# A change to a kernel

A Trainium2 kernel in raw Bass. Each change is traced through the code before it is run; then its result is given, and at the end why.

## The inputs

From the reference program:

~~~python
kernel_name = 'mk_audio_tower_d1_tok_audfeat256_8b3ab7'
~~~

The reference program's inputs, by name, type and shape:

~~~text
x: float32 [8, 3000, 256]
L0_tok_blur_kernel: float32 [3, 1, 256]
L0_attn_Wk: float32 [256, 256]
L0_attn_Wq: float32 [256, 256]
L0_attn_Wv: float32 [256, 256]
L0_attn_Wlr: float32 [256, 1]
L0_attn_blr: float32 [1]
L0_attn_Ws: float32 [2, 256, 256]
L0_attn_bs: float32 [2, 256]
L0_ffn_Wr: float32 [256, 8]
L0_ffn_br: float32 [8]
L0_ffn_W1: float32 [8, 256, 256]
L0_ffn_b1: float32 [8, 256]
L0_ffn_g1: float32 [8, 256]
L0_ffn_be1: float32 [8, 256]
L0_ffn_m1: float32 [8, 256]
L0_ffn_v1: float32 [8, 256]
L0_ffn_W2: float32 [8, 256, 256]
L0_ffn_b2: float32 [8, 256]
L0_ffn_g2: float32 [8, 256]
L0_ffn_be2: float32 [8, 256]
L0_ffn_m2: float32 [8, 256]
L0_ffn_v2: float32 [8, 256]
L0_ffn_Wo: float32 [8, 256, 256]
L0_ffn_bo: float32 [8, 256]
~~~

## The kernel

This version passes the check below. Parts that the changes do not touch are left out, as marked.

~~~python
from contextlib import ExitStack
import concourse.bass as bass
from concourse import mybir
F32 = mybir.dt.float32
F32R = mybir.dt.float32r
ALU = mybir.AluOpType
ACT = mybir.ActivationFunctionType
AX_X = mybir.AxisListType.X
B = 8
D = 256
KT = D // 128
TOK = 125
NJ = 12
TILES = B * NJ
TOKENS = NJ * TOK
CH = 4
CHUNKS = NJ // CH
E = 8
GRP = 4
NTOK = GRP * TOK
TP = TOK + 1
HI, LO = 0, 1
LR, WD, ADAM_EPS, MAX_ALR = 0.001, 0.01, 1e-8, 0.1
LN_EPS, BN_EPS = 1e-5, 1e-3
GRAD_SCALE = MAX_ALR * 2.0 / D
POOL, STATS, RSTD, NORM, X_T, LAYER0, LAYER1, BACK1, GRAD0 = -1, 1, 2, 3, 4, 5, 6, 7, 8
class Step:
    def __init__(self, b, t):
        self.b, self.t = b, t
    def has(self, lag):
        return not isinstance(self.b, int) or 0 <= NJ * self.b + self.t - lag < TILES
    def n(self, lag):
        return self.b * NJ + (self.t - lag + 1)
    def slot(self, lag, ring):
        return (self.t - lag) % ring
    def chunk(self, lag):
        return (self.t - lag) // CH
    def part(self, lag):
        return (self.t - lag) % CH
class Pace:
    def __init__(self, J, n):
        self.J, self.i = J, n
    def has(self, lag=0):
        return not isinstance(self.J, int) or 0 <= 16 * (self.J - 1) + self.i - lag < 16 * NJ
    def n(self, lag=0, per=1):
        return self.J * (16 * per) + per * (self.i - lag + 1 - 16)
    def expert(self, lag=0):
        return (self.i - lag) % E
    def group(self, lag=0):
        return (self.i - lag) // E % 2
    def tile(self, lag):
        b = self.i - lag
        return b if 0 <= b < B and not (isinstance(self.J, int) and self.J >= NJ) else None
    def m(self, b, per=1):
        return self.J * (B * per) + (b + 1) * per
    def has_m(self, b):
        return not isinstance(self.J, int) or self.J * B + b >= 0
def audio_tower(nc, x, blur, wk, wq, wv, wlr, blr, ws, bs, wr, br, w1, b1, g1, be1, m1, v1,
                w2, b2, g2, be2, m2, v2, wo, bo, out):
    h_dram = nc.dram_tensor("h_dram", (B, TOKENS, D), F32, kind="Internal").ap()
    q_dram = nc.dram_tensor("q_dram", (B, TOKENS, D), F32, kind="Internal").ap()
    with ExitStack() as keep:
        def sb_keep(name, shape, dt=F32):
            return keep.enter_context(nc.sbuf_tensor(name, shape, dt))
# ... lines 65 to 76 left out
        with ExitStack() as ex:
            def sb_ex(name, shape, dt=F32):
                return ex.enter_context(nc.sbuf_tensor(name, shape, dt))
# ... lines 80 to 82 left out
def gradient_sweep(nc, x, blur, wk, wq, wv, wlr, blr, ws, bs, norm1, norm2, h_dram, q_dram,
# ... lines 84 to 87 left out
    with ExitStack() as ctx:
        def sb(name, shape, dt=F32):
            return ctx.enter_context(nc.sbuf_tensor(name, shape, dt))
        def psum(name, shape):
            return ctx.enter_context(nc.psum_tensor(name, shape, F32))
        def sem(name):
            return ctx.enter_context(nc.semaphore(name))
# ... lines 95 to 117 left out
        hbuf = sb("hbuf", [TOK, CHUNKS, CH, D])
        qbuf = sb("qbuf", [TOK, 3, D])
        stats = sb("stats", [TOK, 2, 6])
        mv = sb("mv", [TOK, 2, 2])
# ... lines 122 to 130 left out
        x1 = sb("x1", [TOK, 2, D])
# ... lines 132 to 134 left out
        sg1 = sb("sg1", [TOK, 2, D])
        rate = sb("rate", [TOK, 4, 1])
        s1 = sb("s1", [TOK, 2, D])
# ... lines 138 to 153 left out
        p_v = psum("p_v", [128, 512])
        p_z1 = psum("p_z1", [128, 512])
# ... lines 156 to 170 left out
        tok_ops = sem("tok_ops")
        h_stored = [sem(f"h_stored{c}") for c in range(CHUNKS)]
        q_stored = [sem(f"q_stored{r}") for r in range(3)]
        stats_ready = sem("stats_ready")
        mv_ready = sem("mv_ready")
# ... lines 176 to 185 left out
        rate_ready = sem("rate_ready")
# ... lines 187 to 192 left out
        u_ready = sem("u_ready")
# ... lines 194 to 198 left out
        sg1_ready = sem("sg1_ready")
        s1_ready = sem("s1_ready")
        m1_ready = sem("m1_ready")
        f1_ready = sem("f1_ready")
        diff_ready = sem("diff_ready")
# ... lines 204 to 221 left out
        LOADS = 12
        TOK_OPS = 5
        def pool_slot(r):
            return 0 if r == 0 else 1 + (r - 1) % 8
        def gradient_steps(engine, step):
            for t in range(NJ):
                step(Step(0, t))
            with engine.Fori(1, B - 1) as b:
                for t in range(NJ):
                    step(Step(b, t))
            for t in range(NJ):
                step(Step(B - 1, t))
            for t in range(GRAD0):
                step(Step(B, t))
        with nc.Block() as block:
            @block.sync
            def _(sp):
                def load_rows(b, c):
                    one = slice(b, b + 1) if isinstance(b, int) else bass.ds(b, 1)
                    src = x_rows[one].rearrange("a p n -> p (a n)")
                    first, last = (8 * c + 2 if c else 0), min(8 * c + 10, 2 * NJ)
                    sp.dma_start(rows[:, first:last, :].rearrange("p r d -> p (r d)"),
                                 src[:, first * D:last * D]).then_inc(x_loaded[c], 16)
                    if c == CHUNKS - 1:
                        sp.dma_start(rows[0:TOK - 1, 2 * NJ:, :].rearrange("p r d -> p (r d)"),
                                     src[1:TOK, 0:2 * D]).then_inc(x_loaded[c], 16)
                        for r in (2 * NJ, 2 * NJ + 1):
                            sp.dma_start(rows[TOK - 1:TOK, r, :],
                                         src[TOK - 1:TOK, (2 * NJ - 1) * D:]).then_inc(x_loaded[c], 16)
# ... lines 251 to 269 left out
                def step(s):
                    b, t = s.b, s.t
                    if not isinstance(b, int) or b < B:
                        if not isinstance(b, int) or b < B - 1:
                            if t in (5, 9):
                                sp.wait_ge(pooled, s.n(0))
                                load_rows(b + 1, (t - 5) // CH)
                    if t == 0 and isinstance(b, int) and b == 0:
                        return
                    if t == 0 and (not isinstance(b, int) or b < B):
                        sp.wait_ge(pooled, s.n(1))
                        load_rows(b, CHUNKS - 1)
                    if s.has(STATS) and s.part(STATS) == CH - 1:
                        c = s.chunk(STATS)
                        sp.wait_ge(tok_ops, s.n(STATS) * TOK_OPS)
                        bb = b if c >= 0 else b - 1
                        one = slice(bb, bb + 1) if isinstance(bb, int) else bass.ds(bb, 1)
                        c = c % CHUNKS
                        sp.dma_start(h_tok[one].rearrange("a p n -> p (a n)")[:, c * CH * D:(c + 1) * CH * D],
                                     hbuf[:, c, :, :].rearrange("p u d -> p (u d)")).then_inc(h_stored[c], 16)
                    if s.has(LAYER0):
                        j = t - LAYER0
                        bb = b if j >= 0 else b - 1
                        one = slice(bb, bb + 1) if isinstance(bb, int) else bass.ds(bb, 1)
                        j = j % NJ
                        sp.wait_ge(q_copied, s.n(LAYER0))
                        sp.dma_start(q_tok[one].rearrange("a p n -> p (a n)")[:, j * D:(j + 1) * D],
                                     qbuf[:, j % 3, :]).then_inc(q_stored[j % 3], 16)
# ... lines 298 to 308 left out
            def _(po):
# ... lines 310 to 324 left out
                def tokenize(s):
# ... lines 326 to 331 left out
                    po.tensor_tensor(h, pool[:, pool_slot(2 * s.t), :], blur_w[:, 0, :],
                                     ALU.mult).then_inc(tok_ops, 1)
                    if s.has(1):
                        po.wait_ge(tok_ops, s.n(1) * TOK_OPS)
                    po.tensor_tensor(tap1[:, :], pool[:, pool_slot(2 * s.t + 1), :], blur_w[:, 1, :],
                                     ALU.mult).then_inc(tok_ops, 1)
                    po.tensor_tensor(tap2[:, :], pool[:, pool_slot(2 * s.t + 2), :], last,
                                     ALU.mult).then_inc(tok_ops, 1)
                    po.wait_ge(tok_ops, s.n(0) * TOK_OPS - 3)
                    po.tensor_tensor(h, h, tap1[:, :], ALU.add).then_inc(tok_ops, 1)
                    po.wait_ge(tok_ops, s.n(0) * TOK_OPS - 1)
                    po.tensor_tensor(h, h, tap2[:, :], ALU.add).then_inc(tok_ops, 1)
                def step(s):
                    if s.has(RSTD):
                        k = s.slot(RSTD, 2)
                        po.wait_ge(mv_ready, s.n(RSTD))
                        po.tensor_tensor(var_eps[:, k, :], mv[:, k, 1:2], ln_eps[0:TOK, :],
                                         ALU.add).then_inc(eps_added, 1)
                        po.wait_ge(eps_added, s.n(RSTD))
                        if s.has(RSTD + 2):
                            po.wait_ge(xn_ready, s.n(RSTD + 2))
                        po.tensor_tensor(rstd[:, k, :], var_eps[:, k, :], minus_half[0:TOK, 0:1],
                                         ALU.pow).then_inc(rstd_ready, 1)
                    if s.has(GRAD0):
                        k = s.slot(GRAD0, 2)
                        po.wait_ge(dz0h_ready, s.n(GRAD0))
                        if s.has(GRAD0 + 2):
                            po.wait_ge(g0_added, s.n(GRAD0 + 2))
                        po.tensor_tensor(dz0s[:, k, LO, :], dz0[:, k, :], dz0s[:, k, HI, :],
                                         ALU.subtract).then_inc(dz0l_ready, 1)
                    if s.has(NORM):
                        k, r = s.slot(NORM, 2), s.slot(NORM, 6)
                        po.wait_ge(xh_ready, s.n(NORM))
                        po.tensor_tensor(xs[:, r, LO, :], xn[:, k, :], xs[:, r, HI, :],
                                         ALU.subtract).then_inc(xl_ready, 1)
                    if s.has(0):
                        tokenize(s)
                    if s.has(LAYER0):
                        k = s.slot(LAYER0, 2)
                        po.wait_ge(m0_ready, s.n(LAYER0))
                        if s.has(LAYER0 + 4):
                            po.wait_ge(dz0_ready, s.n(LAYER0 + 4))
                        po.tensor_tensor(f0[:, s.slot(LAYER0, 4), :], sg0[:, k, :], m0[:, k, :],
                                         ALU.subtract).then_inc(f0_ready, 1)
                gradient_steps(po, step)
                count = [0]
                def link(ins):
                    count[0] += 1
                    ins.then_inc(bn_done, 1)
                    po.wait_ge(bn_done, count[0])
# ... lines 382 to 392 left out
            def _(act):
                def step(s):
                    if s.has(LAYER1):
# ... lines 396 to 399 left out
                        nc.scalar.activation(sg1[:, k, :], p_z1[0:TOK, 0:D],
                                             ACT.Sigmoid).then_inc(sg1_ready, 1)
                    if s.has(X_T):
                        act.wait_ge(xt_filled, s.n(X_T))
                        if s.has(X_T + 3):
                            act.wait_ge(q_filled, s.n(X_T + 3))
                        nc.scalar.copy(x_t[:, s.slot(X_T, 3)].rearrange("p h k t -> p (h k t)"),
                                       p_t[:, 0:4 * TP]).then_inc(xt_ready, 1)
# ... lines 408 to 413 left out
                    if s.has(NORM):
                        act.wait_ge(xn_ready, s.n(NORM))
                        if s.has(NORM + 6):
                            act.wait_ge(g0_added, s.n(NORM + 6))
                        nc.scalar.copy(xs[:, s.slot(NORM, 6), HI, :],
                                       xn[:, s.slot(NORM, 2), :]).then_inc(xh_ready, 1)
                    if s.has(LAYER0):
                        act.wait_ge(v_filled, s.n(LAYER0))
                        if s.has(LAYER0 + 4):
                            act.wait_ge(back_ready, s.n(LAYER0 + 4))
                        nc.scalar.activation(rate[:, s.slot(LAYER0, 4), :], p_v[0:TOK, D:D + 1], ACT.Sigmoid,
                                             bias=rate_bias[:, :]).then_inc(rate_ready, 1)
                    if s.has(LAYER1):
                        k = s.slot(LAYER1, 2)
# ... lines 428 to 431 left out
                    if s.has(LAYER0):
                        k, r = s.slot(LAYER0, 2), s.slot(LAYER0, 3)
                        act.wait_ge(x1_ready, s.n(LAYER0))
                        if s.has(LAYER0 + 3):
                            act.wait_ge(g1_added, s.n(LAYER0 + 3))
                        nc.scalar.copy(x1s[:, r, HI, :], x1[:, k, :]).then_inc(x1h_ready, 1)
                    if s.has(LAYER0):
                        act.wait_ge(q_filled, s.n(LAYER0))
                        if s.has(LAYER0 + 3):
                            i3 = (s.t - LAYER0) // 3
                            act.wait_ge(q_stored[s.slot(LAYER0, 3)], s.b * 64 + 16 * i3)
                        nc.scalar.copy(qbuf[:, s.slot(LAYER0, 3), :], p_z1[0:TOK, D:2 * D]).then_inc(q_copied, 1)
                    if s.has(LAYER1):
                        act.wait_ge(dz1t_filled, s.n(LAYER1))
# ... lines 446 to 455 left out
                    if s.has(BACK1):
                        k = s.slot(BACK1, 2)
                        act.wait_ge(dz0_ready, s.n(BACK1))
                        if s.has(BACK1 + 2):
                            act.wait_ge(g0_added, s.n(BACK1 + 2))
                        nc.scalar.copy(dz0s[:, k, HI, :], dz0[:, k, :]).then_inc(dz0h_ready, 1)
                gradient_steps(act, step)
                act.wait_ge(par_filled, 1)
                nc.scalar.copy(par_t[:, :, :].rearrange("p i c -> p (i c)"),
                               p_v[:, 0:10 * KT * E]).then_inc(par_ready, 1)
            @block.vector
            def _(dve):
                count = [0]
                def link(ins, s=chain):
                    count[0] += 1
                    ins.then_inc(s, 1)
                    dve.wait_ge(s, count[0])
                def split(high, low, src):
                    link(nc.vector.tensor_copy(high, src))
                    link(nc.vector.tensor_tensor(low, src, high, ALU.subtract))
                def pool_rows(s):
                    t = s.slot(POOL, NJ)
                    c = t // CH
                    b = s.b if s.t - POOL < NJ else s.b + 1
                    dve.wait_ge(x_loaded[c], (b + 1) * (64 if c == CHUNKS - 1 else 16))
                    if s.has(POOL + 3):
                        dve.wait_ge(tok_ops, s.n(POOL + 3) * TOK_OPS)
                    first, last = (2 * t + 1 if t else 0), 2 * t + 3
                    at = pool_slot(first)
                    nc.vector.tensor_tensor(pool[:, at:at + last - first, :], rows[:, first:last, :],
                                            rows[:, first + 1:last + 1, :], ALU.max).then_inc(pooled, 1)
                pool_rows(Step(0, POOL))
                dve.wait_ge(loaded, 16 * LOADS)
                dve.wait_ge(consts, 2)
                link(nc.vector.tensor_copy(eye_r[:, :], eye[:, 0:TP]))
                for p in (0, 32):
                    link(nc.vector.memset(bias_on[p:p + 1, :].bitcast(F32), 1.0))
                dve.wait_ge(setup_t, 1)
                link(nc.vector.tensor_copy(wk_t[:, :, :].rearrange("p k n -> p (k n)"), p_kz[:, :]))
                dve.sem_inc(wk_t_done, 1)
                split(w_v[:, HI, :, 0:D], w_v[:, LO, :, 0:D], raw_v[:, :, :])
                split(w_v[:, HI, :, D:], w_v[:, LO, :, D:], raw_lr[:, :, :])
                split(w_kz[:, HI, :, 0:D], w_kz[:, LO, :, 0:D], raw_k[:, :, :])
                dve.wait_ge(kw0_filled, 1)
                split(w_kz[:, HI, :, D:], w_kz[:, LO, :, D:], p_z1[:, :].rearrange("p (k n) -> p k n", k=KT))
                split(w_q[:, HI], w_q[:, LO], raw_q[:, :, :])
                split(w_1[:, HI], w_1[:, LO], raw_w[:, 1])
                split(bias_h[:, :, :], bias_l[:, :, :], raw_b[:, :, :])
                link(nc.vector.tensor_copy(bias[0:1], bias_h[0:1]))
                link(nc.vector.tensor_copy(bias[32:33], bias_l[32:33]))
                split(w_1t[:, HI].rearrange("p k n -> p (k n)"), w_1t[:, LO].rearrange("p k n -> p (k n)"),
                      p_dx[:, :])
                dve.sem_inc(setup_v, 1)
                def step(s):
                    if s.has(LAYER1):
                        k = s.slot(LAYER1, 2)
                        dve.wait_ge(sg1_ready, s.n(LAYER1))
                        nc.vector.tensor_tensor(s1[:, k, :], p_z1[0:TOK, 0:D], sg1[:, k, :],
                                                ALU.mult).then_inc(s1_ready, 1)
                    if s.has(NORM):
                        k = s.slot(NORM, 2)
                        h = hbuf[:, s.chunk(NORM) % CHUNKS, s.part(NORM), :]
                        dve.wait_ge(rstd_ready, s.n(NORM))
                        if s.has(NORM + 2):
                            dve.wait_ge(xl_ready, s.n(NORM + 2))
                        nc.vector.tensor_scalar(xn[:, k, :], h, mv[:, k, 0:1], rstd[:, k, :],
                                                ALU.subtract, ALU.mult).then_inc(xn_ready, 1)
                    if s.has(LAYER1):
                        k = s.slot(LAYER1, 2)
                        dve.wait_ge(s1_ready, s.n(LAYER1))
                        nc.vector.scalar_tensor_tensor(out=m1[:, k, :], in0=sg1[:, k, :], scalar=1.0,
                                                       in1=s1[:, k, :], op0=ALU.subtract,
                                                       op1=ALU.mult).then_inc(m1_ready, 1)
                        nc.vector.tensor_tensor(diff[:, k, :], u[:, k, :], s1[:, k, :],
                                                ALU.add).then_inc(diff_ready, 1)
                        dve.wait_ge(m1_ready, s.n(LAYER1))
                        nc.vector.tensor_tensor(f1[:, k, :], sg1[:, k, :], m1[:, k, :],
                                                ALU.subtract).then_inc(f1_ready, 1)
                    if s.has(LAYER1):
                        k = s.slot(LAYER1, 2)
                        dve.wait_ge(f1_ready, s.n(LAYER1))
                        if s.has(LAYER1 + 2):
                            dve.wait_ge(dz1l_ready, s.n(LAYER1 + 2))
                        nc.vector.scalar_tensor_tensor(out=dz1[:, k, :], in0=diff[:, k, :],
                                                       scalar=rate[:, s.slot(LAYER1, 4), :],
                                                       in1=f1[:, k, :], op0=ALU.mult,
                                                       op1=ALU.mult).then_inc(dz1_ready, 1)
                    if s.has(LAYER0):
                        k = s.slot(LAYER0, 2)
                        dve.wait_ge(sg0_ready, s.n(LAYER0))
                        nc.vector.tensor_tensor(s0[:, k, :], p_kz[0:TOK, D:2 * D], sg0[:, k, :],
                                                ALU.mult).then_inc(s0_ready, 1)
                    if s.has(LAYER1):
                        k = s.slot(LAYER1, 2)
                        dve.wait_ge(dz1h_ready, s.n(LAYER1))
                        nc.vector.tensor_tensor(dz1s[:, k, LO, :], dz1[:, k, :], dz1s[:, k, HI, :],
                                                ALU.subtract).then_inc(dz1l_ready, 1)
                    if s.has(LAYER0):
                        k = s.slot(LAYER0, 2)
                        dve.wait_ge(s0_ready, s.n(LAYER0))
                        if s.has(LAYER0 + 2):
                            dve.wait_ge(x1h_ready, s.n(LAYER0 + 2))
                        nc.vector.tensor_tensor(x1[:, k, :], p_kz[0:TOK, 0:D], s0[:, k, :],
                                                ALU.add).then_inc(x1_ready, 1)
                        nc.vector.scalar_tensor_tensor(out=m0[:, k, :], in0=sg0[:, k, :], scalar=1.0,
                                                       in1=s0[:, k, :], op0=ALU.subtract,
                                                       op1=ALU.mult).then_inc(m0_ready, 1)
                    if s.has(STATS):
                        h = hbuf[:, s.chunk(STATS) % CHUNKS, s.part(STATS), :]
                        dve.wait_ge(tok_ops, s.n(STATS) * TOK_OPS)
                        nc.vector.bn_stats(stats[:, s.slot(STATS, 2), :], h).then_inc(stats_ready, 1)
                    if s.has(LAYER0):
                        k = s.slot(LAYER0, 2)
                        dve.wait_ge(x1h_ready, s.n(LAYER0))
                        r = s.slot(LAYER0, 3)
                        nc.vector.tensor_tensor(x1s[:, r, LO, :], x1[:, k, :], x1s[:, r, HI, :],
                                                ALU.subtract).then_inc(x1l_ready, 1)
                    if s.has(STATS):
                        dve.wait_ge(stats_ready, s.n(STATS))
                    if s.has(POOL):
                        pool_rows(s)
                    if s.has(STATS):
                        k = s.slot(STATS, 2)
                        nc.vector.bn_aggr(mv[:, k, :], stats[:, k, :]).then_inc(mv_ready, 1)
                    if s.has(BACK1):
                        k = s.slot(BACK1, 2)
                        dve.wait_ge(dx_filled, s.n(BACK1))
                        nc.vector.scalar_tensor_tensor(out=back[:, k, :], in0=diff[:, k, :],
                                                       scalar=rate[:, s.slot(BACK1, 4), :],
                                                       in1=p_dx[0:TOK, 0:D],
                                                       op0=ALU.mult, op1=ALU.add).then_inc(back_ready, 1)
                    if s.has(LAYER0):
                        k = s.slot(LAYER0, 2)
                        dve.wait_ge(rate_ready, s.n(LAYER0))
                        nc.vector.tensor_tensor(u[:, k, :], x1[:, k, :], p_v[0:TOK, 0:D],
                                                ALU.subtract).then_inc(u_ready, 1)
                    if s.has(BACK1):
                        k = s.slot(BACK1, 2)
                        dve.wait_ge(back_ready, s.n(BACK1))
                        dve.wait_ge(f0_ready, s.n(BACK1))
                        if s.has(BACK1 + 2):
                            dve.wait_ge(dz0l_ready, s.n(BACK1 + 2))
                        nc.vector.tensor_tensor(dz0[:, k, :], back[:, k, :], f0[:, s.slot(BACK1, 4), :],
                                                ALU.mult).then_inc(dz0_ready, 1)
                gradient_steps(dve, step)
                count[0] = 0
                A = adam_v
                dve.wait_ge(g0_added, TILES)
                link(nc.vector.tensor_copy(g0_raw[:, :, :].rearrange("p k n -> p (k n)"), p_g0[:, :]), A)
                def adam(g, p, rows_=128, two=None):
                    mag_, ratio_, new = (t[0:rows_, :] if two is None else
                                         t[0:rows_, :].rearrange("p (l n) -> p l n", l=two)
                                         for t in (mag, ratio, stepped))
                    link(nc.vector.tensor_scalar(ratio_, g, GRAD_SCALE, None, ALU.mult), A)
                    link(nc.vector.scalar_tensor_tensor(out=mag_, in0=ratio_, scalar=-1.0, in1=ratio_,
                                                        op0=ALU.mult, op1=ALU.max), A)
                    link(nc.vector.tensor_scalar(mag_, mag_, ADAM_EPS, None, ALU.add), A)
                    link(nc.vector.reciprocal(mag_, mag_), A)
                    link(nc.vector.scalar_tensor_tensor(out=ratio_, in0=ratio_, scalar=LR, in1=mag_,
                                                        op0=ALU.mult, op1=ALU.mult), A)
                    link(nc.vector.scalar_tensor_tensor(out=new, in0=p, scalar=1.0 - LR * WD, in1=ratio_,
                                                        op0=ALU.mult, op1=ALU.subtract), A)
                    return new
                for l, grad in ((1, p_g1), (0, p_kz)):
                    if l == 0:
                        dve.wait_ge(adam_t, 1)
# ... lines 622 to 632 left out
            def _(pe):
# ... lines 634 to 649 left out
                def product(dst, left, right, start=True, stop=True):
                    n = 0
                    for k in range(KT):
                        for h, g in ((HI, HI), (HI, LO), (LO, HI)):
                            n += 1
                            last = mm(dst, left(h, k), right(g, k), start=start and n == 1,
                                      stop=stop and n == 3 * KT, skip_group_check=True)
                    return last
                def transposes(src):
                    for h in (HI, LO):
                        for k in range(KT):
                            at = (h * KT + k) * TP
                            last = mm(p_t[:, at:at + TP], src[:, h, k * 128:(k + 1) * 128],
                                      eye_r[0:TOK, :], start=True, stop=True, skip_group_check=True)
                    return last
                def gradient(dst, left, right, l, first, first_bias):
                    for m in range(KT):
                        for h, g in ((HI, HI), (HI, LO), (LO, HI)):
                            mm(dst[:, m * D:(m + 1) * D], left[:, h, m * 128:(m + 1) * 128],
                               right[:, g, :], start=first, stop=True, skip_group_check=True)
                            first = False
                    for g in (HI, LO):
                        last = mm(p_gb[:, l * D:(l + 1) * D], ones[:, :], right[:, g, :],
                                  start=first_bias, stop=True, skip_group_check=True)
                        first_bias = False
                    return last
                def step(s):
# ... lines 677 to 685 left out
                    if s.has(X_T):
                        pe.wait_ge(xl_ready, s.n(X_T))
                        if s.has(X_T + 1):
                            pe.wait_ge(xt_ready, s.n(X_T + 1))
                        if s.has(LAYER0 + 1):
                            pe.wait_ge(x1t_ready, s.n(LAYER0 + 1))
                        transposes(xs[:, s.slot(X_T, 6)]).then_inc(xt_filled, 1)
                    if s.has(LAYER0):
                        xt = x_t[:, s.slot(LAYER0, 3)]
# ... lines 695 to 701 left out
                        if s.has(LAYER0 + 1):
                            pe.wait_ge(u_ready, s.n(LAYER0 + 1))
                        product(p_v[0:TOK, 0:D + 2], lambda h, k: xt[:, h, k, 0:TOK],
                                lambda h, k: w_v[:, h, k, :]).then_inc(v_filled, 1)
                        if s.has(LAYER1):
                            pe.wait_ge(s1_ready, s.n(LAYER1))
                        product(p_z1[0:TOK, D:2 * D], lambda h, k: xt[:, h, k, 0:TOK],
                                lambda h, k: w_q[:, h, k, :]).then_inc(q_filled, 1)
                    if s.has(BACK1):
                        dt = dz1_t[:, s.slot(BACK1, 2)]
                        pe.wait_ge(dz1t_ready, s.n(BACK1))
                        if s.has(BACK1 + 1):
                            pe.wait_ge(back_ready, s.n(BACK1 + 1))
                        product(p_dx[0:TOK, 0:D], lambda h, k: dt[:, h, k, 0:TOK],
                                lambda h, k: w_1t[:, h, k, :]).then_inc(dx_filled, 1)
                    if s.has(LAYER1):
                        pe.wait_ge(dz1l_ready, s.n(LAYER1))
                        if s.has(X_T):
                            pe.wait_ge(xt_ready, s.n(X_T))
                        else:
                            pe.wait_ge(x1t_ready, s.n(LAYER1))
# ... lines 723 to 727 left out
                    if s.has(LAYER0):
# ... lines 729 to 731 left out
                        elif s.has(X_T):
                            pe.wait_ge(xt_ready, s.n(X_T))
                        transposes(x1s[:, s.slot(LAYER0, 3)]).then_inc(x1t_filled, 1)
                    if s.has(GRAD0):
                        pe.wait_ge(dz0l_ready, s.n(GRAD0))
                        gradient(p_g0, xs[:, s.slot(GRAD0, 6)], dz0s[:, s.slot(GRAD0, 2)], 0,
                                 known and s.b * NJ + s.t == GRAD0, False).then_inc(g0_added, 1)
                gradient_steps(pe, step)
                pe.wait_ge(par_loaded, 160)
                pe.wait_ge(u_ready, TILES)
                for i in range(10):
                    last = nc.tensor.transpose(p_v[:, i * KT * E:(i + 1) * KT * E], par[:, i, :],
# ... lines 744 to 751 left out
def block_sweep(nc, wr, br, ffn_raw, bo, h_dram, q_dram, out, ffn_w, bn_scale, bn_shift,
# ... lines 753 to 756 left out
    with ExitStack() as ctx:
        def sb(name, shape, dt=F32):
            return ctx.enter_context(nc.sbuf_tensor(name, shape, dt))
        def psum(name, shape):
            return ctx.enter_context(nc.psum_tensor(name, shape, F32))
        def sem(name):
            return ctx.enter_context(nc.semaphore(name))
# ... lines 764 to 784 left out
        stats = sb("stats2", [TOK, 6])
        mv = sb("mv2", [TOK, 2, 2])
# ... lines 787 to 830 left out
        mv_ready = sem("mv2_ready")
# ... lines 832 to 862 left out
        SOFT = 8
        ADDS = B - 1
# ... lines 865 to 867 left out
        RING = len(places)
        def raw(n):
            return places[n % RING].rearrange("p (k n) -> p k n", k=KT)
        def wait_low(engine, n):
            i, e = jobs[n]
            if i < 2:
                engine.wait_ge(w12_low, 2 * e + i + 1)
            else:
                engine.wait_ge(w3_low, e + 1)
        def weight_jobs(s, first):
            n = 3 * (s.i - first)
            return range(n, n + 3) if isinstance(s.J, int) and s.J == 0 and 0 <= n < len(jobs) else ()
        def macros(engine, step):
            for J in (0, 1):
                for n in range(16):
                    step(Pace(J, n))
            with engine.Fori(2, NJ) as J:
                for n in range(16):
                    step(Pace(J, n))
            for n in range(16):
                step(Pace(NJ, n))
            for n in range(2):
                step(Pace(NJ + 1, n))
        def retrieves(s):
            return not isinstance(s.J, int) or s.J < NJ
        def col(J, shift):
            j = J + shift
            return slice(j, j + 1) if isinstance(j, int) else bass.ds(j, 1)
        with nc.Block() as block:
            @block.sync
            def _(sp):
# ... lines 899 to 901 left out
                def load_queries(s, b):
                    if s.has_m(b - 4):
                        sp.wait_ge(q1_ready, s.m(b - 4))
                    sp.dma_start(qin[:, b % 4, :], q_j[b, col(s.J, 0)].rearrange("a p d -> p (a d)")
                                 ).then_inc(q_loaded[b % 4], 16)
                def load_tokens(s, b):
                    if s.has_m(b - 8) and s.has():
                        sp.wait_ge(acc_ready, s.J * B + (b + 1 - B))
                    sp.dma_start(res[:, b, :], h_j[b, col(s.J, 0)].rearrange("a p d -> p (a d)")
                                 ).then_inc(h_loaded[b], 16)
                def hand_over(s, g):
                    sp.wait_ge(xt_ready, s.m(GRP * g + GRP - 1))
                    if s.has():
                        sp.wait_ge(l1_filled, Pace(s.J, 8 * g + 7).n(0, 2))
                    at = slice(GRP * g, GRP * g + GRP)
                    sp.dma_start(xt_use[:, :, :, at, :].rearrange("p h k b t -> p (h k) (b t)").bitcast(F32),
                                 xt_new[:, :, :, at, :].rearrange("p h k b t -> p (h k) (b t)").bitcast(F32)
                                 ).then_inc(copied[g], 16)
                def store(s, g, shift):
                    sp.wait_ge(mixed, s.n(2, 4))
                    sp.dma_start(out_j[col(s.J, shift), :, GRP * g:GRP * g + GRP, :].rearrange("a p b d -> p (a b) d"),
                                 acc[:, GRP * g:GRP * g + GRP, :]).then_inc(out_stored[g], 16)
                def step(s):
                    if retrieves(s) and s.i < B:
                        load_queries(s, s.i)
                    if s.tile(2) is not None:
                        load_tokens(s, s.tile(2))
                    for n in weight_jobs(s, 0):
                        i, e = jobs[n]
                        if n >= RING:
                            wait_low(sp, n - RING)
                        sp.dma_start(raw(n), ffn_raw[i][e].rearrange("(k p) n -> p k n", p=128)
                                     ).then_inc(w_loaded[n % RING], 16)
                    if s.i == 1 and s.has(2):
                        store(s, 1, -2)
                    if s.i == 9 and s.has(2):
                        store(s, 0, -1)
                    if retrieves(s) and s.i == 10:
                        hand_over(s, 0)
                    if retrieves(s) and s.i == 15:
                        hand_over(s, 1)
# ... lines 943 to 946 left out
            def _(po):
                def step(s):
                    if s.has() and s.i in (1, 3):
                        g = s.i // 3
                        po.wait_ge(yb_ready, s.J)
                        if s.has(16):
                            po.wait_ge(out_stored[g], s.J * 16 - 16)
                        for b in range(GRP * g, GRP * g + GRP):
                            po.tensor_tensor(acc[:, b, :], res[:, b, :], yb[:, :], ALU.add).then_inc(acc_ready, 1)
                    b = s.tile(4)
                    if b is not None:
                        po.wait_ge(mv_ready, s.m(b))
                        po.tensor_tensor(var_eps[:, :], mv[:, b % 2, 1:2], ln_eps[0:TOK, :],
                                         ALU.add).then_inc(eps_added, 1)
                        po.wait_ge(eps_added, s.m(b))
                        if s.has_m(b - 2):
                            po.wait_ge(xn_ready, s.m(b - 2))
                        po.tensor_tensor(rstd[:, b % 2, :], var_eps[:, :], minus_half[0:TOK, 0:1],
                                         ALU.pow).then_inc(rstd_ready, 1)
                    b = s.tile(5)
                    if b is not None and b > 0:
                        po.wait_ge(xn_ready, s.m(b))
                        if b > 1:
                            po.wait_ge(feat_added, s.J * ADDS + (b - 1))
                        elif s.has_m(-1):
                            po.wait_ge(featl_ready, s.J)
                        po.tensor_tensor(feat[:, :], xn2[:, 0, :] if b == 1 else feat[:, :], xn2[:, b % 2, :],
                                         ALU.add).then_inc(feat_added, 1)
                    for n in weight_jobs(s, 1):
                        i, e = jobs[n]
                        if i < 2:
                            po.wait_ge(w_high, n + 1)
                            po.tensor_tensor(ffn_w[i][:, e, LO], raw(n), ffn_w[i][:, e, HI],
                                             ALU.subtract).then_inc(w12_low, 1)
                macros(po, step)
            @block.scalar
            def _(act):
# ... lines 984 to 996 left out
                def step(s):
                    b = s.tile(2)
# ... lines 999 to 1003 left out
                    b = s.tile(1)
# ... lines 1005 to 1010 left out
                    b = s.tile(0)
# ... lines 1012 to 1016 left out
                    b = s.tile(6)
# ... lines 1018 to 1036 left out
                    b = s.tile(4)
# ... lines 1038 to 1042 left out
                    b = s.tile(3)
# ... lines 1044 to 1051 left out
                    b = s.tile(2)
# ... lines 1053 to 1066 left out
                    b = s.tile(5)
# ... lines 1068 to 1080 left out
            def _(dve):
                dve.wait_ge(const_loaded, 48)
                nc.vector.tensor_copy(w_r[:, HI], raw_r[:, :, :]).then_inc(const_v, 1)
                dve.wait_ge(const_v, 1)
                nc.vector.tensor_tensor(w_r[:, LO], raw_r[:, :, :], w_r[:, HI], ALU.subtract).then_inc(const_v, 1)
                def mix(s, half):
                    e, g = s.expert(2), s.group(2)
                    dve.wait_ge(l3_filled, s.n(2, 2) - (1 - half))
                    for t in range(2):
                        b = GRP * g + 2 * half + t
                        if e == 0:
                            dve.wait_ge(acc_ready, s.J * B + (b + 1 - B - (B if s.i < 2 else 0)))
                        else:
                            dve.wait_ge(mixed, s.n(3, 4) - (3 - 2 * half - t))
                        nc.vector.scalar_tensor_tensor(out=acc[:, b, :], in0=p_3[half][0:TOK, t, :],
                                                       scalar=gate[:, e:e + 1], in1=acc[:, b, :],
                                                       op0=ALU.mult, op1=ALU.add).then_inc(mixed, 1)
                def low(s, lag, full, parts, high, low_):
                    for m in range(KT):
                        dve.wait_ge(high, s.n(lag, 2) - (KT - 1 - m))
                        nc.vector.tensor_tensor(parts[:, LO, m, :], full[:, m, 0:NTOK], parts[:, HI, m, :],
                                                ALU.subtract).then_inc(low_, 1)
                def soft(k, s, ins):
                    ins.then_inc(soft_v, 1)
                    dve.wait_ge(soft_v, s.J * SOFT + k)
                def step(s):
# ... lines 1107 to 1122 left out
                    b = s.tile(2)
                    if b is not None:
# ... lines 1125 to 1127 left out
                        nc.vector.tensor_tensor(rs[:, :], p_z[0:TOK, 0:D], rsg[:, 0, :],
                                                ALU.mult).then_inc(sa_ready, 1)
                        dve.wait_ge(sa_ready, s.m(b))
                        nc.vector.tensor_tensor(q1[:, b % 3, :], qin[:, b % 4, :], rs[:, :],
# ... lines 1132 to 1134 left out
                    b = s.tile(0)
                    if b is not None:
                        dve.wait_ge(qh_ready, s.m(b))
                        nc.vector.tensor_tensor(qs[:, LO, :], qin[:, b % 4, :], qs[:, HI, :],
                                                ALU.subtract).then_inc(ql_ready, 1)
                    if retrieves(s) and s.i == 15:
                        dve.wait_ge(logits_filled, s.J + 1)
# ... lines 1142 to 1156 left out
                    b = s.tile(4)
                    if b is not None:
                        dve.wait_ge(q1_ready, s.m(min(b + 2, B - 1)))
                        dve.wait_ge(sgb_ready, s.m(b))
                        nc.vector.tensor_tensor(rs[:, :], p_z[0:TOK, 0:D], rsg[:, 1, :],
                                                ALU.mult).then_inc(sb_ready, 1)
                        dve.wait_ge(sb_ready, s.m(b))
                        nc.vector.tensor_tensor(rs[:, :], q1[:, b % 3, :], rs[:, :],
# ... lines 1165 to 1171 left out
                    b = s.tile(2)
# ... lines 1173 to 1176 left out
                    b = s.tile(5)
# ... lines 1178 to 1184 left out
                    b4 = s.tile(4)
# ... lines 1186 to 1207 left out
            def _(pe):
                mm = nc.tensor.matmul
                def product(dst, left, right, start=True, stop=True):
                    n = 0
                    for k in range(KT):
                        for h, g in ((HI, HI), (HI, LO), (LO, HI)):
                            n += 1
                            last = mm(dst, left(h, k), right(g, k), start=start and n == 1,
                                      stop=stop and n == 3 * KT, skip_group_check=True)
                    return last
                def transposes(src):
                    for h in (HI, LO):
                        for k in range(KT):
                            at = (h * KT + k) * TP
                            last = mm(p_t[:, at:at + TP], src[:, h, k * 128:(k + 1) * 128],
                                      eye_r[0:TOK, :], start=True, stop=True, skip_group_check=True)
                    return last
                def weights_split(s, lag, layer):
                    if isinstance(s.J, int) and s.J == 1 and 0 <= s.i - lag < E:
                        wait_low(pe, 3 * (s.i - lag) + layer)
                def layer(s, lag, bank, w, rhs, filled):
                    e = s.expert(lag)
                    weights_split(s, lag, lag)
                    for m in range(KT):
                        cols = slice(m * 128, (m + 1) * 128)
                        product(bank[m][:, 0:NTOK], lambda h, k: w[:, e, h, k, cols], rhs).then_inc(filled, 1)
                def layer3(s, half):
                    e = s.expert(2)
                    weights_split(s, 2, 2)
                    if s.has(3):
                        pe.wait_ge(mixed, s.n(3, 4) - 2 * (1 - half))
                    for t in range(2):
                        at = (2 * half + t) * TOK
                        last = product(p_3[half][0:TOK, t, :], lambda h, k: h2s[:, h, k, at:at + TOK],
                                       lambda h, k: ffn_w[2][:, e, h, k, :])
                    last.then_inc(l3_filled, 1)
                def retrieval_layer(l, src, filled):
                    product(p_z[0:TOK, 0:D], lambda h, k: src[:, h, k, 0:TOK],
                            lambda h, k: new_w[:, l, h, k, :], stop=False)
                    mm(p_z[0:TOK, 0:D], bias_on[:, :], new_bias[:, l, :], start=False, stop=True,
                       skip_group_check=True).then_inc(filled, 1)
                def step(s):
# ... lines 1250 to 1260 left out
                    b = s.tile(2)
# ... lines 1262 to 1271 left out
                    b = s.tile(1)
# ... lines 1273 to 1283 left out
                    b = s.tile(6)
# ... lines 1285 to 1302 left out
                    b = s.tile(4)
# ... lines 1304 to 1310 left out
                    b = s.tile(3)
# ... lines 1312 to 1334 left out
_INS = ['x', 'L0_tok_blur_kernel', 'L0_attn_Wk', 'L0_attn_Wq', 'L0_attn_Wv', 'L0_attn_Wlr', 'L0_attn_blr',
# ... lines 1336 to 1338 left out
_OUTS = [((B, TOKENS, D), 'float32')]
def kernel(**inputs):
# ... lines 1341 to 1346 left out
    for name in _INS:
        a = _np.ascontiguousarray(inputs[name])
        arrays[f"in_{name}_dram"] = a
        args.append(nc.dram_tensor(f"in_{name}_dram", a.shape, _mybir.dt.from_np(a.dtype), kind="ExternalInput").ap())
    for i, (shape, dtype) in enumerate(_OUTS):
        dt = _mybir.dt.from_np(_np.dtype(dtype))
        args.append(nc.dram_tensor(f"out_{i}_dram", shape, dt, kind="ExternalOutput").ap())
# ... lines 1354 to 1358 left out
~~~

## The check

Each version is built for the chip and then run in the instruction-level simulator with its race detector on. The run must end, and the outputs must be finite and agree with the reference within bounds. A version can fail by a data race, a semaphore race, a deadlock, NaN or inf, wrong values, a read of memory that it has not written, or a refusal by the build. The simulator fills memory that was never written with NaN and refuses most reads of bytes that still belong to an earlier tile.

## Change 1, to the kernel above

~~~diff
--- before.py
+++ after.py
@@ -23,7 +23,7 @@
 LR, WD, ADAM_EPS, MAX_ALR = 0.001, 0.01, 1e-8, 0.1
 LN_EPS, BN_EPS = 1e-5, 1e-3
 GRAD_SCALE = MAX_ALR * 2.0 / D
-POOL, STATS, RSTD, NORM, X_T, LAYER0, LAYER1, BACK1, GRAD0 = -1, 1, 2, 3, 4, 5, 6, 7, 8
+POOL, STATS, AGGR, RSTD, NORM, X_T, LAYER0, LAYER1, BACK1, GRAD0 = -1, 1, 2, 2, 3, 4, 5, 6, 7, 8
 class Step:
     def __init__(self, b, t):
         self.b, self.t = b, t
@@ -507,11 +507,10 @@
                       p_dx[:, :])
                 dve.sem_inc(setup_v, 1)
                 def step(s):
-                    if s.has(LAYER1):
-                        k = s.slot(LAYER1, 2)
-                        dve.wait_ge(sg1_ready, s.n(LAYER1))
-                        nc.vector.tensor_tensor(s1[:, k, :], p_z1[0:TOK, 0:D], sg1[:, k, :],
-                                                ALU.mult).then_inc(s1_ready, 1)
+                    if s.has(POOL):
+                        pool_rows(s)
+                    if s.has(AGGR):
+                        dve.wait_ge(stats_ready, s.n(AGGR))
                     if s.has(NORM):
                         k = s.slot(NORM, 2)
                         h = hbuf[:, s.chunk(NORM) % CHUNKS, s.part(NORM), :]
@@ -520,6 +519,19 @@
                             dve.wait_ge(xl_ready, s.n(NORM + 2))
                         nc.vector.tensor_scalar(xn[:, k, :], h, mv[:, k, 0:1], rstd[:, k, :],
                                                 ALU.subtract, ALU.mult).then_inc(xn_ready, 1)
+                    if s.has(AGGR):
+                        k = s.slot(AGGR, 2)
+                        nc.vector.bn_aggr(mv[:, k, :], stats[:, k, :]).then_inc(mv_ready, 1)
+                    if s.has(LAYER1):
+                        k = s.slot(LAYER1, 2)
+                        dve.wait_ge(sg1_ready, s.n(LAYER1))
+                        nc.vector.tensor_tensor(s1[:, k, :], p_z1[0:TOK, 0:D], sg1[:, k, :],
+                                                ALU.mult).then_inc(s1_ready, 1)
+                    if s.has(LAYER1):
+                        k = s.slot(LAYER1, 2)
+                        dve.wait_ge(rate_ready, s.n(LAYER1))
+                        nc.vector.tensor_tensor(u[:, k, :], x1[:, k, :], p_v[0:TOK, 0:D],
+                                                ALU.subtract).then_inc(u_ready, 1)
                     if s.has(LAYER1):
                         k = s.slot(LAYER1, 2)
                         dve.wait_ge(s1_ready, s.n(LAYER1))
@@ -560,23 +572,12 @@
                         nc.vector.scalar_tensor_tensor(out=m0[:, k, :], in0=sg0[:, k, :], scalar=1.0,
                                                        in1=s0[:, k, :], op0=ALU.subtract,
                                                        op1=ALU.mult).then_inc(m0_ready, 1)
-                    if s.has(STATS):
-                        h = hbuf[:, s.chunk(STATS) % CHUNKS, s.part(STATS), :]
-                        dve.wait_ge(tok_ops, s.n(STATS) * TOK_OPS)
-                        nc.vector.bn_stats(stats[:, s.slot(STATS, 2), :], h).then_inc(stats_ready, 1)
                     if s.has(LAYER0):
                         k = s.slot(LAYER0, 2)
                         dve.wait_ge(x1h_ready, s.n(LAYER0))
                         r = s.slot(LAYER0, 3)
                         nc.vector.tensor_tensor(x1s[:, r, LO, :], x1[:, k, :], x1s[:, r, HI, :],
                                                 ALU.subtract).then_inc(x1l_ready, 1)
-                    if s.has(STATS):
-                        dve.wait_ge(stats_ready, s.n(STATS))
-                    if s.has(POOL):
-                        pool_rows(s)
-                    if s.has(STATS):
-                        k = s.slot(STATS, 2)
-                        nc.vector.bn_aggr(mv[:, k, :], stats[:, k, :]).then_inc(mv_ready, 1)
                     if s.has(BACK1):
                         k = s.slot(BACK1, 2)
                         dve.wait_ge(dx_filled, s.n(BACK1))
@@ -584,11 +585,10 @@
                                                        scalar=rate[:, s.slot(BACK1, 4), :],
                                                        in1=p_dx[0:TOK, 0:D],
                                                        op0=ALU.mult, op1=ALU.add).then_inc(back_ready, 1)
-                    if s.has(LAYER0):
-                        k = s.slot(LAYER0, 2)
-                        dve.wait_ge(rate_ready, s.n(LAYER0))
-                        nc.vector.tensor_tensor(u[:, k, :], x1[:, k, :], p_v[0:TOK, 0:D],
-                                                ALU.subtract).then_inc(u_ready, 1)
+                    if s.has(STATS):
+                        h = hbuf[:, s.chunk(STATS) % CHUNKS, s.part(STATS), :]
+                        dve.wait_ge(tok_ops, s.n(STATS) * TOK_OPS)
+                        nc.vector.bn_stats(stats[:, s.slot(STATS, 2), :], h).then_inc(stats_ready, 1)
                     if s.has(BACK1):
                         k = s.slot(BACK1, 2)
                         dve.wait_ge(back_ready, s.n(BACK1))
~~~

### Trace

1. Hunks in order.
 - Constants: adds `AGGR = 2`; RSTD stays 2 and the others are unchanged.
 - Top of the vector step: the s1 block leaves the front. `pool_rows(s)` and a `stats_ready` wait at lag AGGR move in (pool, rows, x_loaded, tok_ops, pooled).
 - After NORM: `bn_aggr` at lag 2 (mv, stats, mv_ready), then s1 (p_z1, sg1, s1), then u at lag LAYER1 (x1, p_v, u, rate_ready, u_ready).
 - Middle: the old bn_stats, stats wait, pool_rows and bn_aggr are removed.
 - End: u at LAYER0 is removed; bn_stats moves between back and dz0.

2. Constants. `Step.has`, `n` and `slot` take any lag. At Step(0,2), AGGR gives n = 0*12+(2-2+1) = 1, slot 0. At Step(0,1), 1-2 < 0, so it is skipped. At Step(8,1) the tile is 96+1-2 = 95, the last; at Step(8,2) it is 96 and skipped. So 96 aggregations match 96 statistics.

3. pool_rows first in the step. In step t it handles tile t+1 and waits `tok_ops` at lag POOL+3 = 2, tile t-2. GpSimd tokenizes t-2 in its own step t-2, whose tokenize is partly left out. The load side waits on `pooled`: at t = 5 sp waits `s.n(0)`, tile 5, issued in vector step 4. Running the same maximum earlier in its step leaves those counts alone. For b = 1, t = 0 sp waits `pooled` n(1) = 12, tile 11, pooled in step 10 of b = 0; no cycle arises.

4. Statistics. In step t `bn_stats` writes stats slot (t-1)%2; in step t+1 `dve.wait_ge(stats_ready, s.n(AGGR))` asks for n = t, exactly that tile, before `bn_aggr` reads it. For t = 1: write of slot 0, stats_ready 1; step 2 waits 1 and reads slot 0. The producer is a whole step earlier and the wait is explicit. Is the slot overwritten early? Step 3 writes tile 2 into slot 0 after the aggregation of tile 0 in step 2. Step 3's NORM also waits rstd_ready 1, which needs mv_ready 1, so the reader has finished.

5. mv. In step t `bn_aggr` writes slot (t-2)%2, while NORM in the same step reads slot (t-3)%2, the other one. The slot's old tile t-4 was read by GpSimd's eps add; NORM of t-4 in step t-1 waited for its `rstd_ready`, so that read is over. NORM's own read of the slot, the tile t-4 read, was also issued in step t-1, ahead of that step's bn_stats of tile t-2, whose `stats_ready` the vector queue waits for in step t before the new write; its `xn_ready` inc feeds `xh_ready`, `xl_ready` elsewhere. The old order placed the same-slot read and write within one step, so the distance has grown.

6. Does the later `mv_ready` starve GpSimd? Its step t begins with `po.wait_ge(mv_ready, s.n(RSTD))`, tile t-2, which vector step t now supplies after NORM. NORM needs rstd of t-3, which GpSimd made in step t-1. GpSimd's tokenize of tile t comes after that wait, and vector's bn_stats of tile t is in step t+1. Every arrow points to an equal or earlier step, and within step t: aggregation → rstd only. No loop closes here.

7. s1 after NORM and bn_aggr. It waits `sg1_ready`, tile t-6, made by ScalarE at the front of its step t. The matmul filling p_z1 for it is in unprinted lines of step, so its waits cannot be read. NORM and bn_aggr depend only on GpSimd step t-1 and vector step t-1, so nothing printed runs backwards.

8. u against the PE. In step t u now serves tile t-6: `dve.wait_ge(rate_ready, s.n(LAYER1))`, and ScalarE raised that count in step t-1. The PE overwrites p_v for tile t-5 in step t after `pe.wait_ge(u_ready, s.n(LAYER0 + 1))`, n of t-6. Vector gives that mid-step; what precedes it (sg1 of t-6) comes from ScalarE's first block. At t = 6: rate_ready 1, then u_ready 1, then p_v for tile 1. Vector's own s0 of tile t-5 follows u. PSUM bank: ScalarE's rate read of p_v is complete once rate_ready holds, and the next matmul waits for u. The final `pe.wait_ge(u_ready, TILES)` still reaches 96, at Step(8,5).

9. x1 for u. x1 has two slots; tile t-6's slot is rewritten by tile t-4 in step t+1. u in step t reads it first. x1 of t-6 was written in step t-1 and `dve.wait_ge(x1h_ready, s.n(LAYER0))` in that step implies it had landed. The read is covered.

10. u's reader. Is u complete when diff takes it? The new order on the vector queue, tile t-6, is:
 - s1, `.then_inc(s1_ready, 1)`
 - `dve.wait_ge(rate_ready, s.n(LAYER1))`
 - `nc.vector.tensor_tensor(u[:, k, :], x1[:, k, :], p_v[0:TOK, 0:D], ALU.subtract).then_inc(u_ready, 1)`
 - `dve.wait_ge(s1_ready, s.n(LAYER1))`
 - m1
 - `nc.vector.tensor_tensor(diff[:, k, :], u[:, k, :], s1[:, k, :], ALU.add)`
 At Step(0,6): u writes slot 0 and will bring u_ready to 1; diff reads slot 0. Both use `k = s.slot(LAYER1, 2)`, so the bytes are the same.

11. Does any wait between them cover u? `s1_ready` >= 1 is met by s1, which was issued before u; its value says nothing of u. m1 sits between but nothing waits for m1 until after diff: `dve.wait_ge(m1_ready, ...)` is below it. No printed vector wait names `u_ready`. So diff is issued behind u with no completion of u observed.

12. Was it covered before? Formerly u of tile 0 ran in step 5 and diff in step 6. In step 6 s1 came after u in the queue, and the wait for `s1_ready` preceded diff, so a later vector instruction's completion was observed, and the ScalarE and VectorE queues are strict FIFO. The move puts u after s1, and that cover goes with it.

13. Does order on one engine suffice? The Trainium skill's VectorE page says the pipeline drain does not make a same-engine read after write safe. It also reports, as a measurement on silicon, that one intervening vector op removed the stale read, and m1 is such an op. That is an observation of data, not an ordering by semaphore. In this file, m1 and f1 have diff between them and still carry `dve.wait_ge(m1_ready, ...)`, and each printed same-engine read after write of the old step has a wait. A race detector sees a write and a read of u slot k with nothing ordering them.

14. Remaining place: bn_stats between back and dz0. It waits tok_ops of tile t-1, from GpSimd step t-1. That step's tokenize needs xh_ready of t-4 and dz0h of t-9, both from earlier ScalarE work. dz0 still waits `back_ready` and `f0_ready`, so it is unharmed. All operands moved are the same kinds as before; no space grows.

15. Weighing. Pooling, statistics, mv, x1 and p_v hold on the printed lines, and no cycle appears. The one fault is u → diff in the same step, met first at Step(0,6) and on every later tile. If the simulator executes in order the numbers would even come out right, so the expected form is a report from the race detector. The remaining doubt is whether the detector treats one intervening vector op as enough. The forecast is a data race on u.

Verdict before the run: it fails with a data race (chance of passing: 11 in 100).

### Result

The version failed with a data race.

~~~text
RaceCondition: Single-core race (core 0)
READ(u) without proper synchronization with prior op WRITE(u) which is DVE instruction #50, but this READ is only synchronized with DVE instructions through #49.
Prior Instruction I-2637 : DVE TensorTensor wait:S[rate_ready]>=1 out=[dt.float32@u_set:[[512, 125], [1, 256]]] in=[dt.float32@x1_set:[[512, 125], [1, 256]], dt.float32@p_v_set:[[512, 125], [1, 256]]] op=AluOpType.subtract  update:S[u_ready]++1
Current Instruction I-2640 : DVE TensorTensor out=[dt.float32@diff_set:[[512, 125], [1, 256]]] in=[dt.float32@u_set:[[512, 125], [1, 256]], dt.float32@s1_set:[[512, 125], [1, 256]]] op=AluOpType.add  update:S[diff_ready]++1
~~~

## Trying a fix

Steps 10 to 13 found this fault. WRITE(u), DVE instruction #50, is I-2637; the READ by I-2640, into diff, is synchronized only through #49. The repair makes diff observe that tile's `u_ready` count; waiting directly before diff leaves the moved order intact.

~~~diff
--- before.py
+++ after.py
@@ -539,4 +539,5 @@
                                                        in1=s1[:, k, :], op0=ALU.subtract,
                                                        op1=ALU.mult).then_inc(m1_ready, 1)
+                        dve.wait_ge(u_ready, s.n(LAYER1))
                         nc.vector.tensor_tensor(diff[:, k, :], u[:, k, :], s1[:, k, :],
                                                 ALU.add).then_inc(diff_ready, 1)
~~~

At Step(0,6) the new wait asks for 1, which u of tile 0 supplies from earlier in the same queue; `s.n(LAYER1)` matches u on every later tile, so no cycle arises. The next increment of `u_ready` follows the wait in program order, and no space is added. The printed mv, stats, x1 and p_v orders hold. The risk left is a second fault in left-out lines that this early report hid. Chance of passing: 90 in 100.

The patched version passed the check.

The run confirms the added wait and the count of `u_ready` for every tile; the patched version was not run on a chip. It cures the fault, because `diff` now observes u itself. It gives up only the overlap of u's completion with the issue of `diff`, and keeps every move of the change. Issuing u ahead of s1 would be another place to mend, by queue order; no run tested that.

## Why change 1 failed

The deciding rule is that a read needs, through a wait or an explicit drain, an observed completion of its write, or of a later compute instruction on the writer's in-order queue. It comes from the race detector's message, and the Trainium skill's VectorE page agrees that the drain does not make a same-engine read-after-write safe.

Before the change, s1 came behind u, so the `s1_ready` wait covered both.

Chip harm is open: in that page's measured cases one intervening DVE op removed the stale read, which guarantees nothing for this pair.

The trace in hindsight. The forecast was right. Steps 10 to 12 decided it and hold: they list the new queue order, find that `s1_ready` says nothing of u, and name the cover that the move removed.

Recounted: the last aggregation is tile 95 at Step(8,1), `u_ready` reaches 96 at Step(8,5), and u of tile 0 runs at t = 6.

Step 6 says too much with "aggregation → rstd only": within step t GpSimd also waits for `xh_ready` of tile t-3, which ScalarE makes from that step's `xn`, and for `m0_ready` of tile t-5. These waits close no loop on the printed lines, so the step's conclusion stands.

Step 7 rested partly on left-out lines for the p_z1 fill. The failing run settles the doubt left in step 15: one intervening op is not enough for the detector. The patched version keeps the moved pooling, aggregation and statistics, and its pass agrees with what the trace found for them.

To carry over. When a producer is moved within one vector queue to behind the instruction whose semaphore its reader waits on, check that some wait before the reader still observes the producer or a later compute instruction of that queue, or that an explicit drain stands between the two.
